# A change to a kernel

A Trainium2 kernel in raw Bass. Each change is traced through the code before it is run; then its result is given, and at the end why.

## The inputs

The reference program's inputs, by name, type and shape:

~~~text
x: float32 [32, 64, 512]
ctx_4096: float32 [32, 64, 512]
mask_1x1xSxS2_ff0: float32 [1, 1, 64, 64]
g_xattn: float32 [1]
g_ffn: float32 [1]
L0_xattn_Wq: float32 [4096, 512]
L0_xattn_Wk: float32 [1024, 512]
L0_xattn_Wv: float32 [1024, 512]
L0_xattn_Wo: float32 [512, 4096]
L0_xattn_q_norm_w: float32 [128]
L0_xattn_k_norm_w: float32 [128]
L0_ffn_gate_w: float32 [16, 512]
L0_ffn_w_gate_up: float32 [16, 256, 512]
L0_ffn_w_down: float32 [16, 512, 128]
L0_ffn_shared_w_gate_up: float32 [1024, 512]
L0_ffn_shared_w_down: float32 [512, 512]
~~~

## The kernel

This version passes the check below. Parts that the changes do not touch are left out, as marked.

~~~python
from contextlib import ExitStack
import numpy as np
import concourse.bass as bass
from concourse import mybir
F32 = mybir.dt.float32
F32R = mybir.dt.float32r
BF16 = mybir.dt.bfloat16
I32 = mybir.dt.int32
U32 = mybir.dt.uint32
ALU = mybir.AluOpType
ACT = mybir.ActivationFunctionType
AX = mybir.AxisListType.X
P = 128
B, S, D = 32, 64, 512
T = B * S
KD = D // P
H, KVH, HD = 32, 8, 128
HG = H // KVH
NT = T // P
CT = 2 * P
NC = T // CT
CB = CT // S
# ... lines 23 to 30 stand in the diff
def build(nc, x, ctxT, wk, wv, w_att, w_shd, mask, g_x, g_f, q_w, k_w, gate, w_gu, w_dn, out):
    kbuf = nc.dram_tensor("kbuf", [STEPS, P, CT], F32, kind="Internal").ap()
    vbuf = nc.dram_tensor("vbuf", [STEPS, P, CT], F32, kind="Internal").ap()
    h2buf = nc.dram_tensor("h2buf", [T, D], F32, kind="Internal").ap()
    ybuf = nc.dram_tensor("ybuf", [NB * P, D], F32, kind="Internal").ap()
    slotbuf = nc.dram_tensor("slotbuf", [NB * P, 1], I32, kind="Internal").ap()
    k_st = kbuf.rearrange("(g c) p (b t) -> c b p g t", g=KVH, b=2)
    v_st = vbuf.rearrange("(g c) p (b t) -> c b p g t", g=KVH, b=2)
    h2_t = h2buf.rearrange("(n p) d -> n p d", p=P)
    y_t = ybuf.rearrange("(n p) d -> n p d", p=P)
    with ExitStack() as ctx:
        def sb(name, shape, dt=F32, stack=ctx):
            return stack.enter_context(nc.sbuf_tensor(name, shape, dt))
        def sem(name):
            return ctx.enter_context(nc.semaphore(name))
        ident = sb("ident", [P, P])
        mhalf = sb("mhalf", [P, 16])
        maskb = sb("maskb", [P, S])
        gcol = sb("gcol", [P, 2])
        tg = sb("tg", [P, 2])
        qkw = sb("qkw", [P, 2])
        wqk = sb("wqk", [P, 1])
        tok = sb("tok", [P, NT], I32)
        tri = sb("tri", [P, P])
        trib = sb("trib", [P, P], BF16)
# ... lines 56 to 63 stand in the diff
        with ExitStack() as a:
            hT = sb("hT", [P, NC, 2, KD, CT], F32R, a)
        wgu = sb("wgu", [P, E, KD * 2 * EI])
        with ExitStack() as a:
            W = [[sb(f"w{p}{'hl'[q]}", [P, 4096], F32R, a) for q in range(2)] for p in range(2)]
        with ExitStack() as a:
            xgT = [sb(f"xgT{q}", [P, KD, P], F32, a) for q in range(2)]
            sge = sb("sge", [P, EI], F32, a)
            acte = sb("acte", [P, EI], F32, a)
            acteT = sb("acteT", [P, P], F32, a)
            ye = [sb(f"ye{q}", [P, D], F32, a) for q in range(2)]
            y1 = [sb(f"y1{q}", [P, D], F32, a) for q in range(4)]
            y2 = [sb(f"y2{q}", [P, D], F32, a) for q in range(4)]
        wpad = sb("wpad", [P, 4 * 4096])
        with ExitStack() as a:
            craw = sb("craw", [P, KD, CT], F32, a)
            c_hi = [sb(f"c_hi{q}", [P, KD, CT], F32R, a) for q in range(2)]
            c_lo = [sb(f"c_lo{q}", [P, KD, CT], F32R, a) for q in range(2)]
# ... lines 82 to 107 left out
            qv = sb("qv", [P, 8], F32, a)
            qr = sb("qr", [P, 8], F32, a)
            mx = sb("mx", [P, 8], F32, a)
            sm = sb("sm", [P, 8], F32, a)
            rc = sb("rc", [P, 8], F32, a)
        with ExitStack() as a:
            h2 = [sb(f"h2{q}", [P, D], F32, a) for q in range(4)]
            draw = sb("draw", [P, 4 * D], F32, a)
            lgT = sb("lgT", [E, T], F32, a)
            lgT2 = sb("lgT2", [E, T], F32, a)
        wdn = sb("wdn", [P, E, D])
        m8 = sb("m8", [P, NT, 8])
        i8 = sb("i8", [P, NT, 8], U32)
        rsm = sb("rsm", [P, NT])
        rsr = sb("rsr", [P, NT])
        cw = sb("cw", [P, 2, NT])
        slf = sb("slf", [P, 2, NT])
        sli = sb("sli", [P, 2, NT], I32)
# ... lines 126 to 134 stand in the diff
        st3 = sb("st3", [P, NT, 6])
        mv3 = sb("mv3", [P, NT, 2])
        ve3 = sb("ve3", [P, NT])
        rs3 = sb("rs3", [P, NT])
        nb3 = sb("nb3", [P, NT])
        graw = sb("graw", [P, KD * E])
        with ExitStack() as a:
            g_hl = sb("g_hl", [P, KD, P], F32R, a)
        with ExitStack() as a:
            xg = [sb(f"xg{q}", [P, D], F32, a) for q in range(2)]
        ra = sb("ra", [P, NT, E])
        rb = sb("rb", [P, NT, E])
        oh1 = sb("oh1", [P, NT, E])
        oh2 = sb("oh2", [P, NT, E])
        sgt = [sb(f"sgt{q}", [P, D]) for q in range(1)]
        aft = [sb(f"aft{q}", [P, D]) for q in range(1)]
        rab = sb("rab", [P, NT, E], BF16)
        xt3 = (sgt[0], aft[0])
        PS = [ctx.enter_context(nc.psum_tensor(f"ps{q}", [P, 512], F32)) for q in range(8)]
        setup_in, ident_ok, pool_const, const_act, const_dve = (
            sem("setup_in"), sem("ident_ok"), sem("pool_const"), sem("const_act"), sem("const_dve"))
        ctx_in, x_in, k_stored, v_stored = sem("ctx_in"), sem("x_in"), sem("k_stored"), sem("v_stored")
        kvw_in = [sem(f"kvw_in{q}") for q in range(len(KV_PIECES))]
        kvw_hi, kvw_lo, ctx_hi, ctx_lo = sem("kvw_hi"), sem("kvw_lo"), sem("ctx_hi"), sem("ctx_lo")
        k_done, k_sq, k_ss, k_var, k_rt, kn_done = (
            sem("k_done"), sem("k_sq"), sem("k_ss"), sem("k_var"), sem("k_rt"), sem("kn_done"))
        v_done, v_evac, kT_done, kT_evac = sem("v_done"), sem("v_evac"), sem("kT_done"), sem("kT_evac")
        ln_st, ln_mv, ln_var, ln_rt, h_done, hT_done, hT_hi, hT_lo = (
            sem("ln_st"), sem("ln_mv"), sem("ln_var"), sem("ln_rt"), sem("h_done"), sem("hT_done"),
            sem("hT_hi"), sem("hT_lo"))
        w0_in, w_hi, w_lo, acc_zero = sem("w0_in"), sem("w_hi"), sem("w_lo"), sem("acc_zero")
        wr_in, kt_in, vt_in = sem("wr_in"), sem("kt_in"), sem("vt_in")
        q_done, q_copy, q_sq, ss_done, q_var, q_rt = (
            sem("q_done"), sem("q_copy"), sem("q_sq"), sem("ss_done"), sem("q_var"), sem("q_rt"))
        s_done, s_scaled, s_masked, s_max, s_sub, s_exp, s_sum, s_rcp, p_ready = (
            sem("s_done"), sem("s_scaled"), sem("s_masked"), sem("s_max"), sem("s_sub"), sem("s_exp"),
            sem("s_sum"), sem("s_rcp"), sem("p_ready"))
        sq_pool, sq_b1, sq_r, sq_b2, sq_b3, v_split, pT_hi = (
            sem("sq_pool"), sem("sq_b1"), sem("sq_r"), sem("sq_b2"), sem("sq_b3"), sem("v_split"), sem("pT_hi"))
        pT_done, pT_evac, pv_done, a_hi, a_lo, o_done, acc_done = (
            sem("pT_done"), sem("pT_evac"), sem("pv_done"), sem("a_hi"), sem("a_lo"), sem("o_done"),
            sem("acc_done"))
        x3_in, x1_done, st_done, mv_done, var3, rt3, nb_ok, h2_done, h2_act, h2_stored, h2T_done, h2T_hi, h2T_lo = (
            [sem("x3_in0"), sem("x3_in1")], sem("x1_done"), sem("st_done"), sem("mv_done"), sem("var3"), sem("rt3"),
            sem("nb_ok"), sem("h2_done"), sem("h2_act"), [sem(f"h2_stored{q}") for q in range(4)], sem("h2T_done"), sem("h2T_hi"), sem("h2T_lo"))
        shd_in, shd_hi, shd_lo = sem("shd_in"), sem("shd_hi"), sem("shd_lo")
        g_in, g_hi_ok, g_lo_ok, lg_done, lg_evac, lgt_done = (
            sem("g_in"), sem("g_hi_ok"), sem("g_lo_ok"), sem("lg_done"), sem("lg_evac"), sem("lgt_done"))
        tri_ok, rank_out = sem("tri_ok"), sem("rank_out")
        rt_sub, rt_exp, rt_dve, rank_in, rank_done, slot_ok = (
            sem("rt_sub"), sem("rt_exp"), sem("rt_dve"), sem("rank_in"), sem("rank_done"), sem("slot_ok"))
        zero_st, scat, srow_in, srow_f, srowT, sidx_ok = (
            sem("zero_st"), sem("scat"), sem("srow_in"), sem("srow_f"), sem("srowT"),
            sem("sidx_ok"))
# ... lines 189 to 195 stand in the diff
            [sem("y_st0"), sem("y_st1")])
        y1_in, y2_in, add1, add2, out_st = (
            [sem(f"y1_in{q}") for q in range(4)], [sem(f"y2_in{q}") for q in range(4)], sem("add1"), sem("add2"), sem("out_st"))
        dve_mark, pool_mark = sem("dve_mark"), sem("pool_mark")
# ... lines 200 to 206 stand in the diff
                if z == 3:
                    sp.dma_start(xt[0][:], x[0]).then_inc(x_in, 16)
                src = (wk, wv)[c0 // 4096][:, c0 % 4096:c0 % 4096 + c1 - c0]
                sp.dma_start(accf[:, c0:c1], src).then_inc(kvw_in[z], 16)
            sp.dma_start(qkw[:, 0:1], q_w).then_inc(setup_in, 16)
            sp.dma_start(qkw[:, 1:2], k_w).then_inc(setup_in, 16)
            for j, g in enumerate((g_x, g_f)):
                sp.dma_start(gcol[:, j:j + 1], g.to_broadcast([P, 1])).then_inc(setup_in, 16)
            for j in range(2):
                sp.dma_start(maskb[j * S:(j + 1) * S, :], mask).then_inc(setup_in, 16)
            for n in range(NT):
                if n + 1 < NT:
                    if n >= 1:
                        sp.wait_ge(h_done, n)
                    sp.wait_ge(x_in, 16 * (n + 1))
                    sp.dma_start(xt[(n + 1) % 2][:], x[n + 1]).then_inc(x_in, 16)
                if n % 2 == 0:
# ... lines 224 to 232 left out
                sp.dma_start(v_st[n // 2, n % 2], vo[:].rearrange("p (g t) -> p g t", g=KVH)).then_inc(v_stored, 16)
                sp.wait_ge(kT_evac, 2 * n + 4)
                sp.dma_start(k_st[n // 2, n % 2], ko[:]).then_inc(k_stored, 16)
            sp.wait_ge(v_stored, 16 * NT + 16)
            sp.wait_ge(k_stored, 16 * NT + 16)
# ... lines 238 to 251 left out
            with sp.Fori(0, STEPS - NC) as i:
# ... lines 253 to 257 left out
            with sp.Fori(0, NC - 3) as t:
# ... lines 259 to 267 left out
            sp.dma_start(draw[:], w_shd).then_inc(shd_in, 16)
            sp.dma_start(slotbuf.rearrange("(p b) o -> p (b o)", p=P), zi[:]).then_inc(zero_st, 16)
            for n in range(2 * (NC - 2), NT):
                sp.wait_ge(x1_done, n - 1)
                sp.dma_start(xt3[n % 2][:], x[n]).then_inc(x3_in[n % 2], 16)
            for q in range(4):
                sp.wait_ge(h2_done, q + 1)
                sp.dma_start(h2_t[q], h2[q][:]).then_inc(h2_stored[q], 16)
            with sp.Fori(0, NT // 4 - 1) as m:
                for q in range(4):
                    if q % 2:
                        sp.wait_ge(h2_done, 2 * m + 5 + q // 2)
                    else:
                        sp.wait_ge(h2_act, 2 * m + 1 + q // 2)
                    sp.dma_start(h2_t[4 * m + q + 4], h2[q][:]).then_inc(h2_stored[q], 16)
            for q in range(4):
                sp.wait_ge(h2_stored[q], 16 * (NT // 4) + 16)
# ... lines 285 to 310 stand in the diff
            pool.memset(ident[:], 0.0).then_inc(ident_ok, 1)
            pool.wait_ge(ident_ok, 1)
            pool.affine_select(out=ident[:], in_=ident[:], compare_op=ALU.not_equal, fill=1.0, base=0,
                               pattern=[[-1, P]], channel_multiplier=1).then_inc(ident_ok, 1)
            pool.memset(zi[:], 0).then_inc(pool_const, 1)
            pool.memset(sidx[:], 0).then_inc(pool_const, 1)
            pool.memset(ones[:], 1.0).then_inc(pool_const, 1)
            pool.memset(onesb[:], 1.0).then_inc(pool_const, 1)
            pool.memset(tri[:], 1.0).then_inc(pool_const, 1)
            pool.wait_ge(pool_const, 6)
            pool.affine_select(out=tri[:], in_=tri[:], compare_op=ALU.is_gt, fill=0.0, base=0,
# ... lines 322 to 328 stand in the diff
            with pool.Fori(0, NT) as n:
                pool.wait_ge(ln_var, n + 1)
                pool.tensor_tensor(rs1[:], ve1[:], mhalf[:, 0:1], ALU.pow).then_inc(ln_rt, 1)
                pool.wait_ge(k_var, n + 1)
                pool.tensor_tensor(kr[:], kv_[:], mhalf[:, 0:KVH], ALU.pow).then_inc(k_rt, 1)
            pool.wait_ge(kvw_lo, len(KV_PIECES))
            pool.memset(accf[:, 4096:8192], 0.0).then_inc(acc_zero, 1)
            pool.wait_ge(hT_lo, NT)
            pool.wait_ge(v_stored, 16 * NT + 16)
            pool.wait_ge(k_stored, 16 * NT + 16)
            pool.memset(onec[:], 1.0).then_inc(acc_zero, 1)
            for t in (ah, al):
                pool.memset(t[:, 1].rearrange("p h b s -> p (h b s)").bitcast(F32), 0.0).then_inc(acc_zero, 1)
            def split_squares(j):
                flat = lambda t: t.rearrange("p b h s -> p (b h s)")
                part = [flat(sqb[:, z, 0]) for z in range(3)]
                pool.wait_ge(q_sq, 2 * j + 1)
# ... lines 346 to 348 left out
                pool.sem_inc(pool_mark, 1)
# ... lines 350 to 355 left out
            def split_v(j):
                pool.wait_ge(vt_in, 16 * j + 16)
                pool.wait_ge(pv_done, 2 * j + 2)
                pool.sem_inc(pool_mark, 1)
# ... lines 360 to 367 left out
            pool.memset(accf[:, 0:4096], 0.0).then_inc(acc_zero, 1)
            with pool.Fori(1, STEPS) as j:
                split_squares(j)
                inverse_root(j)
                split_v(j)
            for z, (n0, n1) in enumerate(LN2_GROUPS):
                pool.wait_ge(var3, z + 1)
                pool.tensor_tensor(rs3[:, n0:n1], ve3[:, n0:n1], mhalf[:, 0:n1 - n0], ALU.pow).then_inc(rt3, 1)
            pool.wait_ge(shd_hi, 1)
            pool.wait_ge(o_done, 2 * STEPS + 1)
            pool.tensor_tensor(W[1][0][:, 2048:4096], draw[:], W[1][0][:, 0:2048], ALU.subtract).then_inc(shd_lo, 1)
            pool.wait_ge(slot_ok, 1)
            pool.wait_ge(zero_st, 16)
            for s in range(2):
                for n in range(NT):
                    pool.indirect_dma_start(slotbuf, bass.IndirectOffsetOnAxis(sli[:, s, n:n + 1], 0),
                                            tok[:, n:n + 1], None).then_inc(scat, 16)
# ... lines 385 to 400 stand in the diff
                    pool.wait_ge(add2, n - 3)
                for s, (y, y_in) in enumerate(((y1, y1_in), (y2, y2_in))):
                    pool.indirect_dma_start(y[n % 4][:], None, ybuf,
                                            bass.IndirectOffsetOnAxis(sli[:, s, n:n + 1], 0)).then_inc(y_in[n % 4], 16)
        def group_of(n):
            return 1 + sum(n >= n1 for n0, n1 in LN2_GROUPS)
        def h2_ready(n):
            if n < 4:
                return h2_done, n + 1
            return (h2_done, 5 + (n - 5) // 2) if n % 2 else (h2_act, 1 + (n - 4) // 2)
        def pv_view(bp, b2):
            return PS[4 + b2][:, bp * 256:(bp + 1) * 256].rearrange("p (h s) -> p h s", s=S)
        def split_product(pe, dst, l_hi, l_lo, r_hi, r_lo, first, last):
            pe.matmul(dst, l_hi, r_lo, start=first, stop=False)
            pe.matmul(dst, l_lo, r_hi, start=False, stop=False)
            return pe.matmul(dst, l_hi, r_hi, start=False, stop=last)
        @block.tensor
        def _(pe):
            pe.wait_ge(ident_ok, 2)
            pe.sem_inc(xgT_done, 2)
            pe.sem_inc(ss_done, 1)
            pe.sem_inc(pv_done, 2)
# ... lines 423 to 431 left out
            with pe.Fori(0, NC // 2) as m:
                for cp in range(2):
                    for tt in range(2):
# ... lines 435 to 449 left out
                        for k in range(KD):
                            mm = pe.transpose(PS[6][:, k * P:(k + 1) * P], h1[:, k * P:(k + 1) * P], ident[:])
                        mm.then_inc(hT_done, 1)
                        for j in range(2):
                            pe.wait_ge(kn_done, 2 * n + 3 + j)
                            pe.wait_ge(kT_evac, 2 * n + 1 + j)
                            for q in range(4):
                                mm = pe.transpose(PS[4 + j][:, q * P:(q + 1) * P], kn[:, 4 * j + q, :], ident[:])
                            mm.then_inc(kT_done, 1)
            def q_head(hp, h, chunk, w):
                for k in range(KD):
                    c0 = k * 512 + (2 * hp + h) * P
                    hc = [hT[:, bass.ds(chunk, 1), x_, k, :].rearrange("p a t -> p (a t)") for x_ in range(2)]
# ... lines 463 to 494 left out
            def transpose_probs(i):
                for m in range(4):
# ... lines 497 to 499 left out
                    mm = pe.transpose(PS[2 + m % 2][:, m // 2 * P:(m // 2 + 1) * P], src.rearrange("p b s -> p (b s)"), ident[:])
# ... lines 501 to 543 left out
            def group(i0, p, last=False):
                step(i0, 1, W[p], W[p], W[1 - p], None, i0 + 8)
                with pe.Fori(0, NC - 2) as t:
# ... lines 547 to 549 left out
            with pe.Fori(0, KVH // 2 - 1) as gg:
# ... lines 551 to 569 left out
            def transpose_h2(n):
# ... lines 571 to 573 left out
                for k in range(KD):
                    mm = pe.transpose(PS[n % 4][:, k * P:(k + 1) * P], h2[n % 4][:, k * P:(k + 1) * P], ident[:])
# ... lines 576 to 591 left out
            def gate_up(c, it, halves=(0, 1)):
                if halves[0] == 0:
                    pe.wait_ge(act_f, 4 * c + it + 1)
                for u in halves:
                    for k in range(KD):
                        c0 = k * 2 * SI + u * SI + it * P
                        mm = split_product(pe, PS[2 * (it % 2) + u][:], W[0][0][:, c0:c0 + P],
                                           W[0][1][:, c0:c0 + P], hT[:, bass.ds(2 * c, 2), 0, k, :],
                                           hT[:, bass.ds(2 * c, 2), 1, k, :], k == 0, k == KD - 1)
# ... lines 601 to 622 left out
            for n in range(NT):
                pe.transpose(PS[4][:, n * E:(n + 1) * E], lgT[:, n * P:(n + 1) * P], ident[0:E, 0:E])
                mm = pe.transpose(PS[4][:, (NT + n) * E:(NT + n + 1) * E], lgT2[:, n * P:(n + 1) * P],
                                  ident[0:E, 0:E])
# ... lines 627 to 644 left out
            with pe.Fori(1, 3) as c:
                shared(c)
            gate_up(3, 0)
            pe.wait_ge(srow_f, 1)
            pe.wait_ge(sh_done, 16)
            pe.transpose(PS[7][:, 0:NB], srowf[:], ident[0:NB, 0:NB]).then_inc(srowT, 1)
            gate_up(3, 1)
            gate_up(3, 2)
            def expert_T(b, q):
                pe.wait_ge(xg_in[q], 8 * (b - q) + 16)
                for k in range(KD):
                    mm = pe.transpose(PS[q][:, k * P:(k + 1) * P], xg[q][:, k * P:(k + 1) * P], ident[:])
                mm.then_inc(xgT_done, 1)
            def expert_gate_up(b, q, e, ks):
                for k in ks:
                    mm = pe.matmul(PS[2 + q][:, 0:2 * EI], xgT[q][:, k, :],
                                   wgu[:, bass.ds(e, 1), k * 2 * EI:(k + 1) * 2 * EI].rearrange("p a n -> p (a n)"),
                                   start=(k == 0), stop=(k == KD - 1))
                if ks[-1] == KD - 1:
                    mm.then_inc(eg_done, 1)
# ... lines 665 to 672 stand in the diff
                pe.wait_ge(eT_evac, b + 1)
                pe.wait_ge(ye_ok, b + 1)
                pe.matmul(PS[5 + q][:], acteT[:], wdn[:, bass.ds(e, 1), :].rearrange("p a n -> p (a n)"),
                          start=True, stop=True).then_inc(ed_done, 1)
            gate_up(3, 3, (0,))
            pe.wait_ge(act_f, 17)
            expert_T(0, 0)
            expert_T(1, 1)
            gate_up(3, 3, (1,))
            pe.wait_ge(wdn_in, 16)
            pe.wait_ge(wgu_in, 48)
            pe.wait_ge(act_f, 18)
            e0 = expert_of(0, early=True)
# ... lines 686 to 692 stand in the diff
                pe.wait_ge(e_act, b + 1)
                pe.transpose(PS[4][:, 0:P], acte[:], ident[:]).then_inc(eT_done, 1)
                expert_gate_up(b + 1, 1 - q, e, (2, 3))
# ... lines 696 to 705 stand in the diff
            for it in range(4):
                down(3, it)
        @block.scalar
        def _(act):
            act.sem_inc(v_evac, 2)
            act.sem_inc(kT_evac, 2)
            act.sem_inc(a_hi, 4)
            act.wait_ge(ctx_in, 16)
            act.copy(c_hi[0][:], craw[:]).then_inc(ctx_hi, 1)
            for z, (c0, c1) in enumerate(KV_PIECES):
                act.wait_ge(kvw_in[z], 16)
                act.copy(W[c0 // 4096][0][:, c0 % 4096:c0 % 4096 + c1 - c0], accf[:, c0:c1]).then_inc(kvw_hi, 1)
            act.wait_ge(setup_in, 96)
            act.activation(tg[:], gcol[:], ACT.Tanh).then_inc(const_act, 1)
            act.wait_ge(const_dve, 1)
            def split_first(slices):
                for z in slices:
                    act.copy(W[0][0][:, z * 512:(z + 1) * 512], accf[:, z * 512:(z + 1) * 512]).then_inc(w_hi, 1)
            def kv_tile(c, n, cp, tt, n_last=False):
# ... lines 725 to 735 left out
                act.wait_ge(v_stored, 16 * n + 16)
# ... lines 737 to 740 left out
                act.copy(hT[:, bass.ds(c, 1), 0, :, tt * P:(tt + 1) * P].rearrange("p a k t -> p (a k) t"),
                         PS[6][:].rearrange("p (k t) -> p k t", k=KD)).then_inc(hT_hi, 1)
                act.wait_ge(k_stored, 16 * n + 16)
# ... lines 744 to 747 left out
            with act.Fori(0, NC // 2 - 1) as m:
# ... lines 749 to 753 left out
            act.wait_ge(v_stored, 16 * NT + 16)
            act.wait_ge(k_stored, 16 * NT + 16)
# ... lines 756 to 789 left out
            def split_slice(i, w, sl):
                act.wait_ge(wr_in, 16 * i + 16)
                act.copy(w[0][:, bass.ds(sl * 512, 512)] if not isinstance(sl, int) else
# ... lines 793 to 805 left out
            with act.Fori(0, KVH // 2 - 1) as gg:
                for p in range(2):
                    i0 = 2 * NC * gg + NC * p
                    with act.Fori(0, NC) as t:
# ... lines 810 to 813 left out
            for p in range(2):
                i0 = STEPS - 2 * NC + NC * p
                with act.Fori(0, NC - p) as t:
# ... lines 817 to 823 left out
            for n in range(NT):
# ... lines 825 to 827 left out
                if n + 4 < NT and n % 2 == 0:
                    act.wait_ge(nb_ok, group_of(n + 4))
                    act.wait_ge(rt3, group_of(n + 4))
                    act.wait_ge(h2_stored[n % 4], 16 * (n // 4) + 32)
                    act.activation(h2[n % 4][:], acc[:, n + 4, :], ACT.Identity, bias=nb3[:, n + 4:n + 5],
                                   scale=rs3[:, n + 4:n + 5]).then_inc(h2_act, 1)
            for c in range(4):
                act.wait_ge(lg_done, c + 1)
                act.copy(lgT[:, c * 512:(c + 1) * 512], PS[4 + c][0:E, :]).then_inc(lg_evac, 1)
# ... lines 837 to 840 left out
                    act.wait_ge(act_f, 4 * c + it + 2)
                    act.activation(sgt[0][:], PS[2 * (it % 2)][:], ACT.Silu).then_inc(sil, 1)
                    if first and it == 0:
                        act.wait_ge(rt_sub, 1)
                        act.activation(rb[:], ra[:], ACT.Exp).then_inc(rt_exp, 1)
                    act.wait_ge(act_f, 4 * c + it + 3)
                    act.copy(W[1][1][:, it * 512:(it + 1) * 512], aft[0][:]).then_inc(act_hi, 1)
            silu_split(0, first=True)
            with act.Fori(1, 4) as c:
                silu_split(c)
            def xT_out(b, q):
                act.wait_ge(xgT_done, b + 3)
                act.copy(xgT[q][:].rearrange("p k t -> p (k t)"), PS[q][:]).then_inc(xgT_evac, 1)
            def silu(b, q):
                act.wait_ge(eg_done, b + 1)
                act.activation(sge[:], PS[2 + q][:, 0:EI], ACT.Silu).then_inc(e_sil, 1)
            act.wait_ge(gu_done, 32)
# ... lines 858 to 870 stand in the diff
            dve.sem_inc(a_lo, 4)
            dve.sem_inc(acc_done, 2)
            dve.sem_inc(act_f, 2)
            dve.sem_inc(sh_done, 4)
            dve.sem_inc(ye_ok, 2)
            dve.wait_ge(ctx_hi, 1)
            dve.tensor_tensor(c_lo[0][:], craw[:], c_hi[0][:], ALU.subtract).then_inc(ctx_lo, 1)
            for z, (c0, c1) in enumerate(KV_PIECES):
                dve.wait_ge(kvw_hi, z + 1)
                cs = slice(c0 % 4096, c0 % 4096 + c1 - c0)
                dve.tensor_tensor(W[c0 // 4096][1][:, cs], accf[:, c0:c1], W[c0 // 4096][0][:, cs],
                                  ALU.subtract).then_inc(kvw_lo, 1)
            dve.wait_ge(setup_in, 96)
            dve.tensor_tensor(wqk[:], qkw[:, 0:1], qkw[:, 1:2], ALU.mult).then_inc(const_dve, 1)
            def rest_first(slices):
                for z in slices:
                    dve.wait_ge(w_hi, z + 1)
                    cs = slice(z * 512, (z + 1) * 512)
                    dve.tensor_tensor(W[0][1][:, cs], accf[:, cs], W[0][0][:, cs], ALU.subtract).then_inc(w_lo, 1)
            def kv_tile(c, n, cp, tt, n_last=False):
# ... lines 891 to 893 left out
                dve.sem_inc(dve_mark, 1)
                dve.bn_aggr(mv1[:], st1[:]).then_inc(ln_mv, 1)
                dve.wait_ge(ln_mv, n + 1)
                dve.tensor_scalar(ve1[:], mv1[:, 1:2], EPS, None, ALU.add).then_inc(ln_var, 1)
# ... lines 898 to 905 left out
                dve.tensor_reduce(kss[:], ksq[:].rearrange("p j g d -> p (j g) d"), AX,
                                  ALU.add).then_inc(k_ss, 1)
                dve.wait_ge(k_ss, n + 1)
                dve.tensor_scalar(kv_[:], kss[:], 1.0 / HD, EPS, ALU.mult, ALU.add).then_inc(k_var, 1)
                dve.wait_ge(k_rt, n + 1)
                for j in range(2):
                    dve.tensor_tensor(kn[:, 4 * j:4 * j + 4, :],
                                      PS[j][:].rearrange("p (g d) -> p g d", d=HD),
                                      kr[:, 4 * j:4 * j + 4].unsqueeze(2).to_broadcast([P, 4, HD]),
# ... lines 915 to 919 left out
                dve.tensor_tensor(hT[:, bass.ds(c, 1), 1, :, ts].rearrange("p a k t -> p (a k) t"),
                                  PS[6][:].rearrange("p (k t) -> p k t", k=KD),
                                  hT[:, bass.ds(c, 1), 0, :, ts].rearrange("p a k t -> p (a k) t"),
                                  ALU.subtract).then_inc(hT_lo, 1)
            with dve.Fori(0, NC // 2 - 1) as m:
# ... lines 925 to 937 left out
            def add_out(count, bp, tile):
                dve.wait_ge(o_done, count)
                dst = accf[:, bass.ds(tile * D, D)] if not isinstance(tile, int) else \
                    accf[:, tile * D:(tile + 1) * D]
                dve.tensor_tensor(dst, PS[6 + bp][:], dst, ALU.add).then_inc(acc_done, 1)
# ... lines 943 to 947 left out
            def softmax(j, *meanwhile):
                per_row = lambda t: t[:].unsqueeze(2).to_broadcast([P, 8, S])
                dve.wait_ge(ss_done, j + 2)
                dve.tensor_scalar(qv[:], PS[2][:, 0:8], HD * EPS, None, ALU.add).then_inc(q_var, 1)
                half = lambda t, hp: t[:, CB * hp:CB * hp + CB, :]
                half_row = lambda t, hp: t[:, CB * hp:CB * hp + CB].unsqueeze(2).to_broadcast([P, CB, S])
# ... lines 954 to 960 left out
                dve.tensor_tensor(pb[:], pb[:], maskb[:].unsqueeze(1).to_broadcast([P, 8, S]),
                                  ALU.add).then_inc(s_masked, 1)
# ... lines 963 to 970 left out
                dve.tensor_reduce(sm[:], pb[:], AX, ALU.add).then_inc(s_sum, 1)
# ... lines 972 to 981 left out
            def slice_lo(i, w, sl):
                dve.wait_ge(w_hi, i + 9)
                ws = bass.ds(sl * 512, 512) if not isinstance(sl, int) else slice(sl * 512, (sl + 1) * 512)
                dve.tensor_tensor(w[1][:, ws], wraw[:], w[0][:, ws], ALU.subtract).then_inc(w_lo, 1)
            def residual(n, b):
                row = acc[:, n, :] if isinstance(n, int) else acc[:, bass.ds(n, 1), :].rearrange("p a d -> p (a d)")
                st = st3[:, n, :] if isinstance(n, int) else st3[:, bass.ds(n, 1), :].rearrange("p a d -> p (a d)")
                dve.wait_ge(x3_in[b], 8 * (n - b) + 16)
                dve.scalar_tensor_tensor(out=row, in0=row, scalar=tg[:, 0:1], in1=xt3[b][:],
                                         op0=ALU.mult, op1=ALU.add).then_inc(x1_done, 1)
# ... lines 992 to 1007 left out
            dve.wait_ge(v_stored, 16 * NT + 16)
            dve.wait_ge(k_stored, 16 * NT + 16)
# ... lines 1010 to 1016 left out
            def group(i0, p):
                dve_step(i0, W[1 - p], 0, 0, NT - 1)
                with dve.Fori(0, NC - 2) as t:
                    dve_step(i0 + 1 + t, W[1 - p], t + 1, 2 * t + 2, 2 * t + 1)
                dve_step(i0 + NC - 1, W[1 - p], NC - 1, NT - 2, NT - 3)
            with dve.Fori(0, KVH // 2 - 1) as gg:
# ... lines 1023 to 1033 left out
            with dve.Fori(0, NC - 3) as t:
                dve_step(i0 + 2 + t, W[0], t + 2, 2 * t + 4, 2 * t + 3, (2 * t + 1, 2 * t + 2))
            def statistics(z):
# ... lines 1037 to 1041 left out
                dve.tensor_scalar(ve3[:, n0:n1], mv3[:, n0:n1, 1], EPS, None, ALU.add).then_inc(var3, 1)
            def normalise(n):
                dve.wait_ge(rt3, group_of(n))
                if n >= 4:
                    dve.wait_ge(h2_stored[n % 4], 16 * (n // 4) + 16)
# ... lines 1047 to 1091 left out
            def shared_in(c, it):
                dve.wait_ge(sil, 4 * c + it + 1)
                dve.wait_ge(gu_done, 8 * c + 2 * it + 2)
                if not (isinstance(c, int) and c == 0 and it == 0):
# ... lines 1096 to 1101 left out
            def shared_out(c):
                for tl in range(4):
                    dve.wait_ge(dn_done, 4 * c + tl + 1)
                    n = 4 * c + tl
                    dst = accf[:, n * D:(n + 1) * D] if isinstance(n, int) else accf[:, bass.ds(n * D, D)]
                    dve.scalar_tensor_tensor(out=dst, in0=PS[4 + tl][:], scalar=tg[:, 1:2], in1=dst,
                                             op0=ALU.mult, op1=ALU.add).then_inc(sh_done, 1)
# ... lines 1109 to 1113 left out
            def link(ins):
                links[0] += 1
                ins.then_inc(rt_dve, 1)
                dve.wait_ge(rt_dve, links[0])
            over_e = lambda t: t.unsqueeze(2).to_broadcast([P, NT, E])
            over_n = lambda t: t.unsqueeze(1).to_broadcast([P, NT, E])
# ... lines 1120 to 1122 left out
            link(dve.tensor_copy(ra[:], logits2))
            link(dve.tensor_tensor(ra[:], logits, ra[:], ALU.add))
            link(dve.tensor_reduce(rsm[:], ra[:], AX, ALU.max))
            dve.tensor_tensor(ra[:], ra[:], over_e(rsm[:]), ALU.subtract).then_inc(rt_sub, 1)
            dve.wait_ge(rt_exp, 1)
            link(dve.tensor_reduce(rsm[:], rb[:], AX, ALU.add))
            link(dve.reciprocal(rsr[:], rsm[:]))
            link(dve.tensor_tensor(rb[:], rb[:], over_e(rsr[:]), ALU.mult))
# ... lines 1131 to 1136 left out
            link(dve.tensor_tensor(rsm[:], m8[:, :, 0], m8[:, :, 1], ALU.add))
            link(dve.reciprocal(rsr[:], rsm[:]))
            link(dve.tensor_tensor(cw[:, 0, :], m8[:, :, 0], rsr[:], ALU.mult))
            link(dve.tensor_tensor(cw[:, 1, :], m8[:, :, 1], rsr[:], ALU.mult))
            link(dve.tensor_scalar(cw[:], cw[:], tg[:, 1:2], None, ALU.mult))
            dve.wait_ge(st_done, 2 * NT)
            for s, oh in enumerate((oh1, oh2)):
                link(dve.tensor_copy(slf[:, s, :], i8[:, :, s]))
                link(dve.tensor_tensor(oh[:], over_n(iota_e[:]), over_e(slf[:, s, :]), ALU.is_equal))
            dve.tensor_tensor(rab[:], oh1[:], oh2[:], ALU.add).then_inc(rank_in, 1)
            shared_in(0, 1)
            dve.wait_ge(rank_done, 1)
            dve.tensor_copy(ra[:].rearrange("p n e -> p (n e)"), PS[5][:, 0:NT * E]).then_inc(rank_out, 1)
            dve.tensor_scalar(stb[:], PS[6][:, 0:E], 1.0 / P, None, ALU.mult).then_inc(rank_out, 1)
            shared_in(0, 2)
            dve.wait_ge(rank_out, 2)
            link(dve.tensor_tensor(rb[:], over_e(stb[:]), over_n(iota_e[:]), ALU.is_gt))
            link(dve.tensor_reduce(nbk[:], rb[:], AX, ALU.add))
            link(dve.tensor_tensor_scan(endb[:], ones[:, 0:E], nbk[:], 0.0, ALU.mult, ALU.add))
            link(dve.tensor_tensor(stb[:], endb[:], nbk[:], ALU.subtract))
            link(dve.tensor_scalar(stb[:], stb[:], float(P), None, ALU.mult))
            link(dve.tensor_tensor(ra[:], ra[:], over_n(stb[:]), ALU.add))
            shared_in(0, 3)
# ... lines 1160 to 1173 stand in the diff
            with dve.Fori(1, 3) as c:
                shared(c)
            dve.wait_ge(srow_in, 16)
            dve.tensor_copy(srowf[:], srow[:]).then_inc(srow_f, 1)
            shared_in(3, 0)
            dve.wait_ge(srowT, 1)
            dve.tensor_copy(sidx[:, 0:NB], PS[7][:, 0:NB]).then_inc(sidx_ok, 1)
            for it in range(1, 4):
                shared_in(3, it)
            def gated(b, q):
# ... lines 1184 to 1198 stand in the diff
                    row = acc[:, n, :] if isinstance(n, int) else \
                        acc[:, bass.ds(n, 1), :].rearrange("p a d -> p (a d)")
                    w = [cw[:, z, n:n + 1] if isinstance(n, int) else cw[:, z, bass.ds(n, 1)] for z in range(2)]
                    dve.wait_ge(y1_in[q], 16 * m + 16)
                    dve.scalar_tensor_tensor(out=row, in0=y1[q][:], scalar=w[0], in1=row,
                                             op0=ALU.mult, op1=ALU.add).then_inc(add1, 1)
                    dve.wait_ge(add1, n + 1)
                    dve.wait_ge(y2_in[q], 16 * m + 16)
                    dve.scalar_tensor_tensor(out=row, in0=y2[q][:], scalar=w[1], in1=row,
                                             op0=ALU.mult, op1=ALU.add).then_inc(add2, 1)
            combine(0)
            shared_out(3)
            dve.wait_ge(sh_done, 20)
            with dve.Fori(1, NT // 4) as m:
                combine(m)
def kernel(**inputs):
    import numpy as np
# ... lines 1216 to 1228 left out
    arrays = {
# ... lines 1230 to 1241 left out
        "w_gu": pt(a["L0_ffn_w_gate_up"].reshape(E, 2 * EI, KD, P).transpose(0, 3, 2, 1).reshape(E, P, KD * 2 * EI)),
# ... lines 1243 to 1251 left out
~~~

## The check

Each version is built for the chip and then run in the instruction-level simulator with its race detector on. The run must end, and the outputs must be finite and agree with the reference within bounds. A version can fail by a data race, a semaphore race, a deadlock, NaN or inf, wrong values, a read of memory that it has not written, or a refusal by the build. The simulator fills memory that was never written with NaN and refuses most reads of bytes that still belong to an earlier tile.

## Change 1, to the kernel above

~~~diff
--- before.py
+++ after.py
@@ -23,8 +23,8 @@
 STEPS = KVH * NC
 E, EI = 16, 128
 SI = 512
-NB = (2 * T + E * (P - 1)) // P + 1
-NBX = NB + 2
+NB = (2 * T + E * (P - 1)) // P
+PAIRS = (NB - 3) // 2
 EPS = 1e-5
 LN2_GROUPS = ((0, 8), (8, 14), (14, 16))
 KV_PIECES = ((0, 1024), (1024, 2048), (2048, 4096), (4096, 6144), (6144, 8192))
@@ -56,8 +56,8 @@
         onesb = sb("onesb", [P, P], BF16)
         ones = sb("ones", [P, E])
         iota_e = sb("iota_e", [P, E])
-        iota_b = sb("iota_b", [P, NBX])
-        sidx = sb("sidx", [P, NBX], I32)
+        iota_b = sb("iota_b", [P, NB])
+        sidx = sb("sidx", [P, NB], I32)
         zi = sb("zi", [P, NB], I32)
         acc = sb("acc", [P, NT, D])
         accf = acc[:].rearrange("p n d -> p (n d)")
@@ -126,9 +126,9 @@
         nbk = sb("nbk", [P, E])
         endb = sb("endb", [P, E])
         stb = sb("stb", [P, E])
-        ebf = sb("ebf", [1, NBX])
-        ebi = sb("ebi", [1, NBX], I32)
-        ebw = sb("ebw", [1, NBX], I32)
+        ebf = sb("ebf", [1, NB])
+        ebi = sb("ebi", [1, NB], I32)
+        ebw = sb("ebw", [1, NB], I32)
         srow = sb("srow", [NB, P], I32)
         srowf = sb("srowf", [NB, P])
         icur = [sb(f"icur{q}", [P, 1], I32) for q in range(2)]
@@ -189,7 +189,7 @@
         gu_done, sil, act_f, act_hi, act_lo, dn_done, sh_done = (
             sem("gu_done"), sem("sil"), sem("act_f"), sem("act_hi"), sem("act_lo"), sem("dn_done"),
             sem("sh_done"))
-        wgu_in, wdn_in = sem("wgu_in"), sem("wdn_in")
+        wgu_in, wgu_last, wdn_in = sem("wgu_in"), sem("wgu_last"), sem("wdn_in")
         ic_ok, xg_in, xgT_done, xgT_evac, eg_done, e_sil, e_act, eT_done, eT_evac, ed_done, ye_ok, y_st = (
             sem("ic_ok"), [sem("xg_in0"), sem("xg_in1")], sem("xgT_done"), sem("xgT_evac"), sem("eg_done"),
             sem("e_sil"), sem("e_act"), sem("eT_done"), sem("eT_evac"), sem("ed_done"), sem("ye_ok"),
@@ -200,7 +200,7 @@
         block = ctx.enter_context(nc.Block())
         @block.sync
         def _(sp):
-            for s in (v_stored, k_stored, *y_st, *h2_stored):
+            for s in (v_stored, k_stored, *y_st, *h2_stored, wgu_last):
                 sp.sem_inc(s, 16)
             sp.dma_start(craw[:], ctxT[0]).then_inc(ctx_in, 16)
             for z, (c0, c1) in enumerate(KV_PIECES):
@@ -285,26 +285,28 @@
             sp.wait_ge(shd_lo, 1)
             sp.wait_ge(slot_ok, 1)
             sp.dma_start(wdn[:], w_dn.rearrange("e p n -> p e n")).then_inc(wdn_in, 16)
-            def load_gate_up(c):
+            def load_gate_up(c, done=wgu_in):
                 sp.wait_ge(gu_done, 8 * c + 8)
                 sp.dma_start(wgu[:, bass.ds(4 * c, 4), :],
-                             w_gu[bass.ds(4 * c, 4)].rearrange("e p n -> p e n")).then_inc(wgu_in, 16)
+                             w_gu[bass.ds(4 * c, 4)].rearrange("e p n -> p e n")).then_inc(done, 16)
             with sp.Fori(0, 3) as c:
                 load_gate_up(c)
             sp.wait_ge(scat, 16 * 2 * NT)
             sp.dma_start(srow[:], slotbuf.rearrange("(b p) o -> b (p o)", p=P)).then_inc(srow_in, 16)
-            load_gate_up(3)
-            with sp.Fori(0, NB // 2) as bb:
+            load_gate_up(3, done=wgu_last)
+            def store_block(b, q):
+                sp.wait_ge(ye_ok, b + 3)
+                sp.dma_start(y_t[b], ye[q][:]).then_inc(y_st[q], 16)
+            with sp.Fori(0, NB // 2) as m:
                 for q in range(2):
-                    b = 2 * bb + q
-                    sp.wait_ge(ye_ok, b + 3)
-                    sp.dma_start(y_t[b], ye[q][:]).then_inc(y_st[q], 16)
+                    store_block(2 * m + q, q)
+            store_block(NB - 1, 0)
             with sp.Fori(0, NT) as n:
                 sp.wait_ge(add2, n + 1)
                 sp.dma_start(out[n], acc[:, n, :]).then_inc(out_st, 16)
             sp.wait_ge(out_st, 16 * NT)
             sp.wait_ge(wdn_in, 16)
-            sp.wait_ge(wgu_in, 64)
+            sp.wait_ge(wgu_last, 32)
         @block.gpsimd
         def _(pool):
             pool.memset(mhalf[:], -0.5).then_inc(pool_const, 1)
@@ -322,7 +324,7 @@
                                pattern=[[1, P]], channel_multiplier=-1).then_inc(pool_const, 1)
             pool.iota(iota_e[:], pattern=[[1, E]], base=0, channel_multiplier=0,
                       allow_small_or_imprecise_dtypes=True).then_inc(pool_const, 1)
-            pool.iota(iota_b[:], pattern=[[1, NBX]], base=0, channel_multiplier=0,
+            pool.iota(iota_b[:], pattern=[[1, NB]], base=0, channel_multiplier=0,
                       allow_small_or_imprecise_dtypes=True).then_inc(pool_const, 1)
             pool.iota(tok[:], pattern=[[P, NT]], base=0, channel_multiplier=1).then_inc(pool_const, 1)
             pool.wait_ge(pool_const, 10)
@@ -385,16 +387,18 @@
             pool.wait_ge(sidx_ok, 1)
             for q in range(4):
                 pool.wait_ge(h2_stored[q], 16 * (NT // 4) + 16)
-            with pool.Fori(0, NBX // 2) as m:
+            def gather_block(b, q):
+                pool.wait_ge(xgT_done, b + 1)
+                pool.tensor_copy(icur[q][:], sidx[:, bass.ds(b, 1)]).then_inc(ic_ok, 1)
+                pool.wait_ge(ic_ok, b + 1)
+                pool.sem_inc(pool_mark, 1)
+                pool.indirect_dma_start(xg[q][:], None, h2buf,
+                                        bass.IndirectOffsetOnAxis(icur[q][:, 0:1], 0)).then_inc(xg_in[q], 16)
+            with pool.Fori(0, NB // 2) as m:
                 for q in range(2):
-                    b = 2 * m + q
-                    pool.wait_ge(xgT_done, b + 1)
-                    pool.tensor_copy(icur[q][:], sidx[:, bass.ds(b, 1)]).then_inc(ic_ok, 1)
-                    pool.wait_ge(ic_ok, b + 1)
-                    pool.sem_inc(pool_mark, 1)
-                    pool.indirect_dma_start(xg[q][:], None, h2buf,
-                                            bass.IndirectOffsetOnAxis(icur[q][:, 0:1], 0)).then_inc(xg_in[q], 16)
-            pool.wait_ge(y_st[0], 16 * (NB // 2) + 16)
+                    gather_block(2 * m + q, q)
+            gather_block(NB - 1, 0)
+            pool.wait_ge(y_st[0], 16 * (NB // 2) + 32)
             pool.wait_ge(y_st[1], 16 * (NB // 2) + 16)
             for n in range(NT):
                 if n >= 4:
@@ -665,8 +669,8 @@
             def expert_of(b, early=False):
                 e = pe.value_load(ebi[0:1, bass.ds(b, 1)], min_val=0, max_val=E - 1)
                 if early:
-                    loads = pe.value_load(ebw[0:1, bass.ds(b, 1)], min_val=48, max_val=64)
-                    pe.wait_ge(wgu_in, loads)
+                    loads = pe.value_load(ebw[0:1, bass.ds(b, 1)], min_val=16, max_val=32)
+                    pe.wait_ge(wgu_last, loads)
                 return e
             def expert_down(b, q):
                 e = expert_of(b)
@@ -686,7 +690,8 @@
             pe.wait_ge(xgT_evac, 1)
             expert_gate_up(0, 0, e0, range(KD))
             def expert_step(b, q, early=False):
-                expert_T(b + 2, q)
+                if not isinstance(b, int) or b + 2 < NB:
+                    expert_T(b + 2, q)
                 e = expert_of(b + 1, early)
                 pe.wait_ge(xgT_evac, b + 2)
                 expert_gate_up(b + 1, 1 - q, e, (0, 1))
@@ -696,10 +701,15 @@
                 expert_down(b, q)
             for b in range(2):
                 expert_step(b, b, early=True)
-            pe.wait_ge(wgu_in, 64)
-            with pe.Fori(1, NB // 2) as m:
+            pe.wait_ge(wgu_last, 32)
+            with pe.Fori(1, PAIRS) as m:
                 for q in range(2):
                     expert_step(2 * m + q, q)
+            expert_step(NB - 3, 0)
+            expert_step(NB - 2, 1)
+            pe.wait_ge(e_act, NB)
+            pe.transpose(PS[4][:, 0:P], acte[:], ident[:]).then_inc(eT_done, 1)
+            expert_down(NB - 1, 0)
             pe.wait_ge(ye_ok, NB + 2)
             pe.wait_ge(eT_evac, NB)
             pe.wait_ge(sidx_ok, 1)
@@ -858,13 +868,17 @@
             xT_out(0, 0)
             xT_out(1, 1)
             silu(0, 0)
-            with act.Fori(0, NB // 2) as m:
-                for q in range(2):
-                    b = 2 * m + q
+            def act_block(b, q):
+                if not isinstance(b, int) or b + 2 < NB:
                     act.wait_ge(eg_done, b + 1)
                     xT_out(b + 2, q)
-                    act.wait_ge(e_act, b + 1)
-                    silu(b + 1, 1 - q)
+                act.wait_ge(e_act, b + 1)
+                silu(b + 1, 1 - q)
+            with act.Fori(0, PAIRS) as m:
+                for q in range(2):
+                    act_block(2 * m + q, q)
+            act_block(NB - 3, 0)
+            act_block(NB - 2, 1)
         @block.vector
         def _(dve):
             dve.sem_inc(kn_done, 2)
@@ -1160,14 +1174,14 @@
             for s, oh in enumerate((oh1, oh2)):
                 link(dve.tensor_tensor(rb[:], oh[:], ra[:], ALU.mult))
                 link(dve.tensor_reduce(slf[:, s, :], rb[:], AX, ALU.add))
-            ebt = lgT[0:1, 0:NBX * E].rearrange("p (b e) -> p b e", e=E)
-            link(dve.tensor_tensor(ebt, endb[0:1, :].unsqueeze(1).to_broadcast([1, NBX, E]),
-                                   iota_b[0:1, :].unsqueeze(2).to_broadcast([1, NBX, E]), ALU.is_le))
+            ebt = lgT[0:1, 0:NB * E].rearrange("p (b e) -> p b e", e=E)
+            link(dve.tensor_tensor(ebt, endb[0:1, :].unsqueeze(1).to_broadcast([1, NB, E]),
+                                   iota_b[0:1, :].unsqueeze(2).to_broadcast([1, NB, E]), ALU.is_le))
             link(dve.tensor_reduce(ebf[:], ebt, AX, ALU.add))
             link(dve.tensor_scalar(ebf[:], ebf[:], float(E - 1), None, ALU.min))
             link(dve.tensor_copy(ebi[:], ebf[:]))
             link(dve.tensor_scalar(ebf[:], ebf[:], float(3 * E // 4), 16.0, ALU.is_ge, ALU.mult))
-            link(dve.tensor_scalar(ebf[:], ebf[:], 48.0, None, ALU.add))
+            link(dve.tensor_scalar(ebf[:], ebf[:], 16.0, None, ALU.add))
             link(dve.tensor_copy(ebw[:], ebf[:]))
             dve.tensor_copy(sli[:], slf[:]).then_inc(slot_ok, 1)
             shared_out(0)
@@ -1184,15 +1198,19 @@
                 dve.wait_ge(e_sil, b + 1)
                 dve.tensor_tensor(acte[:], PS[2 + q][:, EI:2 * EI], sge[:], ALU.mult).then_inc(e_act, 1)
             gated(0, 0)
-            with dve.Fori(0, NB // 2) as m:
+            def dve_block(b, q):
+                dve.wait_ge(eT_done, b + 1)
+                dve.tensor_copy(acteT[:], PS[4][:, 0:P]).then_inc(eT_evac, 1)
+                if not isinstance(b, int) or b + 1 < NB:
+                    gated(b + 1, 1 - q)
+                dve.wait_ge(ed_done, b + 1)
+                dve.wait_ge(y_st[q], 8 * (b - q) + 16)
+                dve.tensor_copy(ye[q][:], PS[5 + q][:]).then_inc(ye_ok, 1)
+            with dve.Fori(0, PAIRS) as m:
                 for q in range(2):
-                    b = 2 * m + q
-                    dve.wait_ge(eT_done, b + 1)
-                    dve.tensor_copy(acteT[:], PS[4][:, 0:P]).then_inc(eT_evac, 1)
-                    gated(b + 1, 1 - q)
-                    dve.wait_ge(ed_done, b + 1)
-                    dve.wait_ge(y_st[q], 16 * m + 16)
-                    dve.tensor_copy(ye[q][:], PS[5 + q][:]).then_inc(ye_ok, 1)
+                    dve_block(2 * m + q, q)
+            for b in range(NB - 3, NB):
+                dve_block(b, b % 2)
             def combine(m):
                 for q in range(4):
                     n = 4 * m + q
~~~

### Trace

1. The diff in order.
- Constants: NB loses its `+ 1`; NBX goes; `PAIRS = (NB - 3) // 2`.
- `iota_b`, `sidx`, `ebf`, `ebi`, `ebw` shrink to NB columns; `zi`, `srow`, `srowf`, `slotbuf`, `ybuf` follow NB.
- New semaphore `wgu_last`, preset to 16 by SP; the fourth `wgu` load increments it.
- SP stores through `store_block`, plus one tail store; the final wait is `wgu_last` 32.
- Pool: `gather_block` pairs plus one tail block; the `y_st[0]` wait becomes `+ 32`.
- PE: register wait on `wgu_last`; guarded `expert_T`; Fori to PAIRS; static steps NB-3 and NB-2; a tail on PS[4] and PS[5].
- ACT: `act_block`, PAIRS plus two static blocks. DVE: 16/32 instead of 48/64; `dve_block`, PAIRS plus three static blocks.

2. Constants. T = 2048, so 2T = 4096 and E*(P-1) = 2032; 6128 // 128 = 47. NB goes from 48 to 47. Are 47 blocks enough for any routing? The padded block count is at most (4096 + 16*127)/128 = 47.875, and it is an integer, so at most 47. Every slot in `sli` is below 6016, inside `slotbuf` and `ybuf`. PAIRS = 22 covers blocks 0..43; static blocks are 44 (q 0), 45 (q 1), 46 (q 0), whose parities match.

3. Shapes. `zi` [128,47] fills `slotbuf` of 6016 rows; `srow` [47,128] reads it all. The transpose of `srowf` uses `ident[0:47, 0:47]` and writes PS[7][:, 0:47], fp32, 188 bytes in one bank. `sidx[:, 0:NB]` is now the whole tensor. `ebt` takes 752 of the 2048 columns of `lgT`. The largest index into `ebi` is 46, into `sidx` 46. Everything is in bounds, fp32/int32 operands keep 4-byte starts, and SBUF use falls.

4. `wgu_last`. Can a wait for 16 be met by two different increments? SP executes `sem_inc(s, 16)` at its start, long before it issues `load_gate_up(3, done=wgu_last)`, so 16 is always the preset. Only the full DMA brings 32. The Trainium skill's DMA page says only the full 16 of a DMA means its data landed, and that DMAs sharing a semaphore can blur counts; here a single DMA rides on `wgu_last`. `wgu_in` now totals 3*16 = 48, and PE's `wait_ge(wgu_in, 48)` needs all three loads complete. The same skill page asks for a semaphore that is 0 at first DMA use. Does the preset break this? The increment is relative, and both wait values, 16 and 32, include the preset, so no count is off.

5. Register values. `ebf` is (e >= 12)*16, then +16: 16 for e in 0..11, 32 for 12..15. `min_val=16, max_val=32` admits both. An expert 12..15 waits for the load of `wgu[12:16]`; a smaller one reads slices covered by `wgu_in` 48. `ebw` is linked before the copy that raises `slot_ok`; SP waits `slot_ok` before the `wdn` load and PE waits `wdn_in` 16, so the read is ordered. Blocks 0, 1, 2 use the early path, then PE waits 32. SP needs `gu_done` 32 for this load, produced by `gate_up(3, 3, (1,))` before PE's waits. No cycle there.

6. Gathers. `xgT_done` starts at 2. Block b waits b+1, that is b-1 transposes, so block b-2 has left `xg[q]`. Block 0: 1. Block 20: 21. Block 46: 47, that is 45 transposes, the last `expert_T(44)`, issued in step 42. PE's `expert_T(46, 0)` waits `xg_in[0]` for 8*46+16 = 384 = 24*16; q 0 gets 24 gathers. `expert_T(45, 1)` waits 368 = 23*16. `ic_ok` reaches 47. `icur[q]` is rewritten only after the DMA that read it completed, through the same chain.

7. PE loop. Static b = 0, 1 transpose blocks 2, 3; Fori m = 1..21 gives b = 2..43 and blocks 4..45; step 44 transposes 46; in step 45, 47 < 47 is false, so it is skipped. Total `xgT_done` is 49. Is PS[0] free for block 46? Step 43 waited `xgT_evac` 45, so block 44 is out. Step 45 waits `xgT_evac` 47: ACT issues blocks 0, 1, then b+2 for b = 0..44, 47 in all.

8. ACT tail. `act_block(44, 0)`: `eg_done` 45 from step 43, `xgT_done` 49 from step 44, copy to `xgT[0]`, `e_act` 45, `silu(45, 1)` on `eg_done` 46 from step 44. `act_block(45, 1)`: skips the copy and its wait; does the removed `eg_done` 46 wait protect anything else? It guarded only `xgT[1]`, not written here. `e_act` 46 protects `sge`; `silu(46, 0)` waits `eg_done` 47, given by step 45. `e_sil` ends at 47.

9. DVE tail. `dve_block(44)`: `eT_done` 45, evacuates PS[4], `gated(45)` gives `e_act` 46, `ed_done` 45, `y_st[0]` 8*44+16 = 368 = preset 16 + 22 stores. Block 45: `eT_done` 46, `gated(46)` gives `e_act` 47, `ed_done` 46, `y_st[1]` 368. Block 46: `eT_done` 47, no `gated`, `ed_done` 47, `y_st[0]` 384 = 16 + 23 stores, the last being block 44, so `ye[0]` is free. In the loop 8*(b-q)+16 equals the old 16m+16. `acteT` is rewritten only after the prior `ed_done`.

10. Is there a cycle across the tails? PE step 45: `gate_up` 46 first half, `e_act` 46 (from DVE block 44, whose `eT_done` 45 is PE step 44), transpose, second half raises `eg_done` 47, `expert_down(45)` needs `eT_evac` 46, which DVE gives before `gated(46)`. Then PE waits `e_act` 47: ACT's `silu(46)` already has `eg_done` 47. The new transpose writes PS[4] after `eT_evac` 46, so its last reader is done. `expert_down(46, 0)` needs `eT_evac` 47 and `ye_ok` 47 = 2 + 45, so PS[5]'s block 44 was copied. It closes.

11. End. `ye_ok` totals 49: PE's NB+2 = 49 and the tail store's b+3 = 49 match. `eT_evac` 47 = NB guards PS[4] before `down(3, it)`. `y_st[0]` = 16 + 24*16 = 400, and Pool waits 368+32 = 400; `y_st[1]` = 16 + 23*16 = 384 = 368+16. All of `ybuf` is written before the combine gathers. SP's last wait, `wgu_last` 32, is its total.

12. Semaphores: the printed names come to about 150 with the new one, under the 256 on the core that the Trainium skill's overview gives, of which some are reserved.

13. Weighing. No count, shape or order came out wrong. The riskiest new access is the tail transpose of `acte` into PS[4] followed by the write of PS[5]; `wait_ge(e_act, NB)` with `eT_evac` 46 and `ye_ok` 47 close it. The fourth load's separate semaphore is closed by the waits for 16 and 32. The forecast is a pass, with a small remainder for left-out lines.

Verdict before the run: it passes the check (chance of passing: 93 in 100).

### Result

The version passed the check.

## Why change 1 passed

A near version failed with a semaphore race:

~~~text
SemaphoreRace: SP (I-419) increments semaphore 219:wgu_in from 48 to 64 and is not ordered after PE (I-4194)'s wait for it >= 48, which can be met by SP (I-413) (incremented it to 16), SP (I-413) (incremented it to 32), SP (I-413) (incremented it to 48) and also by SP (I-413) (incremented it to 32), SP (I-413) (incremented it to 48) and this update: on hardware the wait may pass after either.
~~~

From that version to this one (the hunks that bear on the fault; one other is left out):

~~~diff
--- before.py
+++ after.py
@@ -190,5 +190,5 @@
             sem("gu_done"), sem("sil"), sem("act_f"), sem("act_hi"), sem("act_lo"), sem("dn_done"),
             sem("sh_done"))
-        wgu_in, wdn_in = sem("wgu_in"), sem("wdn_in")
+        wgu_in, wgu_last, wdn_in = sem("wgu_in"), sem("wgu_last"), sem("wdn_in")
         ic_ok, xg_in, xgT_done, xgT_evac, eg_done, e_sil, e_act, eT_done, eT_evac, ed_done, ye_ok, y_st = (
             sem("ic_ok"), [sem("xg_in0"), sem("xg_in1")], sem("xgT_done"), sem("xgT_evac"), sem("eg_done"),
@@ -201,5 +201,5 @@
         @block.sync
         def _(sp):
-            for s in (v_stored, k_stored, *y_st, *h2_stored):
+            for s in (v_stored, k_stored, *y_st, *h2_stored, wgu_last):
                 sp.sem_inc(s, 16)
             sp.dma_start(craw[:], ctxT[0]).then_inc(ctx_in, 16)
@@ -286,13 +286,13 @@
             sp.wait_ge(slot_ok, 1)
             sp.dma_start(wdn[:], w_dn.rearrange("e p n -> p e n")).then_inc(wdn_in, 16)
-            def load_gate_up(c):
+            def load_gate_up(c, done=wgu_in):
                 sp.wait_ge(gu_done, 8 * c + 8)
                 sp.dma_start(wgu[:, bass.ds(4 * c, 4), :],
-                             w_gu[bass.ds(4 * c, 4)].rearrange("e p n -> p e n")).then_inc(wgu_in, 16)
+                             w_gu[bass.ds(4 * c, 4)].rearrange("e p n -> p e n")).then_inc(done, 16)
             with sp.Fori(0, 3) as c:
                 load_gate_up(c)
             sp.wait_ge(scat, 16 * 2 * NT)
             sp.dma_start(srow[:], slotbuf.rearrange("(b p) o -> b (p o)", p=P)).then_inc(srow_in, 16)
-            load_gate_up(3)
+            load_gate_up(3, done=wgu_last)
             def store_block(b, q):
                 sp.wait_ge(ye_ok, b + 3)
@@ -670,6 +670,6 @@
                 e = pe.value_load(ebi[0:1, bass.ds(b, 1)], min_val=0, max_val=E - 1)
                 if early:
-                    loads = pe.value_load(ebw[0:1, bass.ds(b, 1)], min_val=48, max_val=64)
-                    pe.wait_ge(wgu_in, loads)
+                    loads = pe.value_load(ebw[0:1, bass.ds(b, 1)], min_val=16, max_val=32)
+                    pe.wait_ge(wgu_last, loads)
                 return e
             def expert_down(b, q):
@@ -702,5 +702,5 @@
             for b in range(2):
                 expert_step(b, b, early=True)
-            pe.wait_ge(wgu_in, 64)
+            pe.wait_ge(wgu_last, 32)
             with pe.Fori(1, PAIRS) as m:
                 for q in range(2):
@@ -1182,5 +1182,5 @@
             link(dve.tensor_copy(ebi[:], ebf[:]))
             link(dve.tensor_scalar(ebf[:], ebf[:], float(3 * E // 4), 16.0, ALU.is_ge, ALU.mult))
-            link(dve.tensor_scalar(ebf[:], ebf[:], 48.0, None, ALU.add))
+            link(dve.tensor_scalar(ebf[:], ebf[:], 16.0, None, ALU.add))
             link(dve.tensor_copy(ebw[:], ebf[:]))
             dve.tensor_copy(sli[:], slf[:]).then_inc(slot_ok, 1)
~~~

The easiest place to break is the wait for the first three `wgu` loads. In the near version all four loads incremented `wgu_in`, and PE waited for 48. The message says this wait can be met by SP (I-413)'s three updates, or by two of them and SP (I-419)'s update, the fourth load. That load is held by SP's earlier waits, such as `scat`, and by `gu_done` at 32; neither of these shows that the earlier loads have landed.

The rule comes from the message, and the Trainium skill's DMA page agrees: DMAs sharing a semaphore can fill each other's counts, so each in-flight slot should have its own.

`load_gate_up(3, done=wgu_last)` keeps it right. `wgu_in` now ends at 48, which takes all three loads. `wgu_last` holds 16 from SP's early `sem_inc`, so the register wait for 16 passes on the preset, and 32 needs the whole fourth load. `min_val=16, max_val=32` and DVE's `16.0` match.

The shared `wgu_in` with waits for 48 and 64 also stands in the passing kernel before the change. Why that run was not flagged is not shown. Likely I-4194 is the static wait or an early register wait holding 48; the message does not say which.

The 47-block tails close as well: `ye_ok` ends at 49, `y_st[0]` at 400 and `y_st[1]` at 384.

The trace in hindsight. The forecast was right. Step 4 decided it: "`wgu_in` now totals 3*16 = 48", with one DMA on `wgu_last`. Step 13 ranks the tail transpose as riskiest and puts the load semaphore second; the near version failed at the latter. Step 5 takes the `gu_done` increments from left-out lines, though `gate_up` and the wait for 32 are printed. Step 12's 150 is right (149 by recount), but ids likely start at 100, since `wgu_in` is the 120th name and has id 219; the last would be 248. The result settles, for the simulator, the doubts over the preset, the ids and the tail counts; it settles nothing about the chip.

To carry over. When a kernel waits for an intermediate count on a semaphore that a later DMA also increments, check whether that DMA can be issued both before the wait passes and before the increments it counts have arrived; if so, the count does not show that the earlier loads have landed, and a separate semaphore for the later DMA makes it do so.
